# A change to a kernel

A Trainium2 kernel in raw Bass. Each change is traced through the code before it is run; then its result is given, and at the end why.

## The inputs

The reference program's inputs, by name, type and shape:

~~~text
x: float32 [16, 128, 1024]
ctx_4096: float32 [16, 128, 1024]
g_xattn: float32 [2]
g_ffn: float32 [2]
L0_xattn_Wq: float32 [1024, 1024]
L0_xattn_bq: float32 [1024]
L0_xattn_Wk: float32 [1024, 1024]
L0_xattn_bk: float32 [1024]
L0_xattn_Wv: float32 [1024, 1024]
L0_xattn_bv: float32 [1024]
L0_xattn_interference: float32 [16, 4, 4]
L0_xattn_amp: float32 [1]
L0_xattn_Wo: float32 [1024, 1024]
L0_xattn_bo: float32 [1024]
L0_ffn_W: float32 [1024, 1024]
L0_ffn_bias: float32 [1024]
L0_ffn_A: float32 [16, 16, 1024]
L0_ffn_Bf: float32 [16, 1024, 16]
L0_ffn_coeffs: float32 [16]
L0_ffn_scales: float32 [16]
L1_xattn_Wq: float32 [128, 128]
L1_xattn_bq: float32 [128]
L1_xattn_Wk: float32 [128, 128]
L1_xattn_bk: float32 [128]
L1_xattn_Wv: float32 [128, 128]
L1_xattn_bv: float32 [128]
L1_xattn_Wo: float32 [128, 128]
L1_xattn_bo: float32 [128]
L1_ffn_weight: float32 [1024, 1024]
L1_ffn_bias: float32 [1024]
L1_ffn_centroids: float32 [64, 1024]
L1_ffn_assignments: int32 [1024]
~~~

## The kernel

This version passes the check below. Parts that the changes do not touch are left out, as marked.

~~~python
from contextlib import ExitStack
import numpy as np
import concourse.bass as bass
from concourse import mybir
F32 = mybir.dt.float32
F32R = mybir.dt.float32r
BF16 = mybir.dt.bfloat16
I32 = mybir.dt.int32
ALU = mybir.AluOpType
ACT = mybir.ActivationFunctionType
X = mybir.AxisListType.X
P = 128
B = 16
D = 1024
NC = D // P
TOK = B * P
M = 4
HD = 16
HP = 32
UH = 8
NU = D // (UH * HD)
WIN, PADL = 16, 8
TSTEP = P - WIN + 1
NT1 = 9
# ... lines 25 to 31 stand in the diff
    return t + START + 1 - depth
def t_range(i):
    if i == 0:
# ... lines 35 to 40 stand in the diff
    def __init__(self, nc):
        super().__init__()
        self.nc, self.sems = nc, []
        self.callback(self.clear)
    def clear(self):
        self.nc.clear_and_free_semaphores(self.sems)
        self.nc.all_engine_barrier()
def scope(nc, ctx):
    def sb(name, shape, dt=F32):
        return ctx.enter_context(nc.sbuf_tensor(name, shape, dt))
    def ps(name, shape, dt=F32):
        return ctx.enter_context(nc.psum_tensor(name, shape, dt))
    def sem(name):
        ctx.sems.append(nc.alloc_semaphore(name=name))
        return ctx.sems[-1]
    return sb, ps, sem
def begin(eng, *sems):
    for s in sems:
        eng.sem_inc(s, START)
def one_ahead(eng, turns, first, second, started=False):
    if not started:
        first(0, 0)
    with eng.Fori(0, turns // 2 - 1) as i:
# ... lines 64 to 69 left out
def setup(nc, e):
    with Stage(nc) as ctx:
        sb, ps, sem = scope(nc, ctx)
        rep_mask = sb("rep_mask", [P, P])
        perm = sb("perm", [P, P])
        coef = sb("coef", [P, NC, M])
        amp = sb("amp", [P, 1])
        coefs = sb("coefs", [P, NC, M])
        tmp = sb("tmp", [P, NC, P])
# ... lines 79 to 87 stand in the diff
        def _(sp):
            for dst, src in ((e.ident[:], e.i["ident"]), (rep_mask[:], e.i["rep_mask"]), (perm[:], e.i["perm"]),
                             (coef[:], e.i["coef"]), (amp[:], rep(e.i["amp"])),
# ... lines 91 to 96 stand in the diff
            act.activation(e.gate[:], graw[:], ACT.Tanh).then_inc(gate, 1)
        @block.vector
        def _(dve):
            dve.wait_ge(ld, 160)
            dve.tensor_copy(bvr[:], bv[:].unsqueeze(2).to_broadcast([P, NC, P]))
            dve.tensor_scalar(coefs[:], coef[:], amp[:, 0:1], 0.1, ALU.mult, ALU.mult).then_inc(vec, 1)
            dve.wait_ge(vec, 1)
            axm = lambda a: a.rearrange("p (a x m) -> p a x m", a=2, m=2)
            for c in range(NC):
                co = coefs[:, c, :].rearrange("p (m a) -> p a m", a=2).unsqueeze(2).to_broadcast([P, 2, 32, 2])
                dve.tensor_tensor(axm(tmp[:, c, :]), axm(rep_mask[:]), co, ALU.mult).then_inc(vec, 1)
            for c in range(NC):
                dve.wait_ge(vec, 2 + c)
                dve.tensor_tensor(e.fold[:, c, :], tmp[:, c, :], perm[:], ALU.add).then_inc(folded, 1)
# ... lines 111 to 116 left out
            dve.wait_ge(gate, 1)
        @block.tensor
        def _(pe):
            for c in range(NC):
                pe.wait_ge(folded, c + 1)
                pe.matmul(pb[:, 0, 2 * c:2 * c + 2], e.fold[:, c, :], bqk[:, :, c], start=True, stop=True,
                          skip_group_check=True)
                m = pe.matmul(pv[:, c // 4, c % 4 * P:(c % 4 + 1) * P], bvr[:, c, :], e.fold[:, c, :],
                              start=True, stop=True, skip_group_check=True)
            m.then_inc(pe_done, 1)
class FoldedWeight:
    def __init__(self, nc, ctx, e, name, src, scale=1.0, share=None, raw=None):
        sb, ps, sem = scope(nc, ctx)
        self.e, self.src, self.scale = e, src, scale
# ... lines 131 to 138 left out
        self.loaded = [sem(f"{name}_loaded{k}") for k in range(RAW)]
# ... lines 140 to 142 left out
    def load(self, sp):
        w = self.src.rearrange("(o p) c -> o p c", p=P)
        with sp.Fori(0, NC // RAW) as i:
            for k in range(RAW):
                sp.wait_ge(self.folded, free(self.base + RAW * i + k, RAW))
# ... lines 148 to 160 left out
    def _views(self, i, k, h, banks):
        v = banks[:, 2 * (k % 2) + h, :].rearrange("p (c o) -> p c o", c=4)
        at = (slice(None), slice(4 * h, 4 * h + 4), bass.ts(RAW * i + k, P))
        return v, self.hi[at], self.lo[at]
    def split_hi(self, act, banks):
        if not self.base:
            begin(act, self.hi_done)
        with act.Fori(0, NC // RAW) as i:
            for k in range(RAW):
                act.wait_ge(self.folded, done(self.base + RAW * i + k))
                for h in range(2):
                    v, hi, _ = self._views(i, k, h, banks)
# ... lines 173 to 188 left out
        sb, ps, sem = scope(nc, ctx)
        self.src, self.lowrank, self.raw, self.a, self.bt = src, lowrank, raw, a, bt
# ... lines 191 to 198 left out
        self.summed = sem(f"{name}_summed")
    def load_lowrank(self, sp):
        a, bt, co, sc = self.lowrank
        for dst, src in ((self.ce[:, 0, :], co), (self.ce[:, 1, :], sc),
                         (self.bt, bt.rearrange("(k p) n -> p k n", p=P)),
                         (self.a, a.rearrange("(k p) n -> p k n", p=P))):
# ... lines 205 to 252 left out
        sb, ps, sem = scope(nc, ctx)
# ... lines 254 to 257 left out
        self.mark = sb(f"{name}_mark", [P, 1])
# ... lines 259 to 284 left out
class Norm:
    def __init__(self, nc, ctx, name):
        sb, ps, sem = scope(nc, ctx)
# ... lines 288 to 292 left out
        self.mark = sb(f"{name}_mark", [P, 1])
# ... lines 294 to 307 left out
    def run(self, dve, t, k, src, dst):
# ... lines 309 to 315 left out
        dve.tensor_scalar(self.veps[:, k:k + 1], self.mv[:, k, 1:2], 1e-5, None, ALU.add).then_inc(self.step, 1)
        dve.wait_ge(self.root, t + 2)
        return dve.tensor_scalar(dst, src, self.mv[:, k, 0:1], self.rstd[:, k:k + 1], ALU.subtract, ALU.mult)
def project_q(nc, e):
    G = B // 2
    with Stage(nc) as ctx:
        sb, ps, sem = scope(nc, ctx)
        w = FoldedWeight(nc, ctx, e, "wq", e.i["Wq0"], QS)
        ln = Norm(nc, ctx, "qln")
        xin = sb("q_xin", [P, 4, D]); xn = sb("q_xn", [P, 2, D])
        xt = [sb("q_xt_hi", [P, 2, NC, 2 * P], F32R), sb("q_xt_lo", [P, 2, NC, 2 * P], F32R)]
        out = [sb("q_out_hi", [P, 2, 2, NC, P], F32R), sb("q_out_lo", [P, 2, 2, NC, P], F32R)]
        tb = ps("q_tb", [P, 4, 512]); qb = ps("q_qb", [P, 4, 512])
        x_in = [sem(f"q_x_in{k}") for k in range(4)]
        normed = sem("q_normed"); turned = sem("q_turned"); xhi = sem("q_xhi"); xlo = sem("q_xlo")
        mm = sem("q_mm"); qhi = sem("q_qhi"); qlo = sem("q_qlo")
        q_out = [sem(f"q_q_out{s}") for s in range(2)]
        block = ctx.enter_context(nc.Block())
        by_batch = lambda a: a.rearrange("p (b t) -> p b t", b=2)
        @block.sync
        def _(sp):
            begin(sp, *q_out)
            def load(g, s, i):
                for k in range(2):
                    sp.wait_ge(normed, free(2 * g + k, 4))
                    sp.dma_start(xin[:, 2 * s + k, :], e.i["x"][2 * g + k]).then_inc(x_in[2 * s + k], 16)
            def store(g, s, i):
                sp.wait_ge(qlo, done(NC * g + NC - 1))
# ... lines 344 to 350 stand in the diff
            load(1, 1, 0)
            staggered(sp, G, 2, [(2, load), (0, store)], started=(load,))
            for k in range(2):
                sp.wait_ge(q_out[k], 64 * (G // 2) + START)
        @block.gpsimd
        def _(pool):
            ln.pool(pool, G)
        @block.vector
        def _(dve):
            begin(dve, normed, xlo, qlo)
            def normalise(g, s, i):
                for k in range(2):
                    dve.wait_ge(x_in[2 * s + k], 16 * i + 16)
                    dve.wait_ge(turned, free(2 * g + k))
                    ln.run(dve, 2 * g + k, k, xin[:, 2 * s + k, :], xn[:, k, :]).then_inc(normed, 1)
            def turned_lo(g, s, i):
                for k in range(2):
                    dve.wait_ge(xhi, done(2 * g + k))
                    for h in range(2):
                        at = (slice(None), s, slice(4 * h, 4 * h + 4), slice(k * P, (k + 1) * P))
                        a = dve.tensor_tensor(xt[1][at], tb[:, 2 * k + h, :].rearrange("p (c t) -> p c t", c=4),
                                              xt[0][at].bitcast(F32), ALU.subtract)
                    a.then_inc(xlo, 1)
            def outputs(g, s, first):
                for o in range(first, first + NC // 2):
                    dve.wait_ge(qhi, done(NC * g + o))
                    dve.scalar_tensor_tensor(out[1][:, s, :, o, :], by_batch(qb[:, o % 4, 0:2 * P]),
                                             e.bqf[:, o:o + 1], out[0][:, s, :, o, :].bitcast(F32),
                                             ALU.add, ALU.subtract).then_inc(qlo, 1)
# ... lines 380 to 382 left out
        def _(act):
            begin(act, xhi, qhi)
            def turned_hi(g, s, i):
                for k in range(2):
                    act.wait_ge(turned, done(2 * g + k))
# ... lines 388 to 390 left out
                    a.then_inc(xhi, 1)
            def outputs(g, s, i, first):
                if first == 0:
                    act.wait_ge(q_out[s], 64 * i + START)
                for o in range(first, first + NC // 2):
                    act.wait_ge(mm, done(NC * g + o))
# ... lines 397 to 401 left out
        def _(pe):
            begin(pe, turned, mm)
            def weights():
                w.fold(pe, qb)
                w.ready(pe)
            def turn(g, s, i):
                for k in range(2):
                    pe.wait_ge(normed, done(2 * g + k))
                    pe.wait_ge(xlo, free(2 * g + k))
                    for c in range(NC):
                        m = pe.transpose(tb[:, 2 * k + c // 4, c % 4 * P:(c % 4 + 1) * P],
                                         xn[:, k, c * P:(c + 1) * P], e.ident[:])
                    m.then_inc(turned, 1)
            def product(g, s, first):
                pe.wait_ge(xlo, done(2 * g + 1))
                for o in range(first, first + NC // 2):
                    pe.wait_ge(qlo, free(NC * g + o, 4))
                    three_passes(pe, qb[:, o % 4, 0:2 * P],
                                 lambda x, c: (w.hi, w.lo)[x][:, c, o * P:(o + 1) * P],
                                 lambda y, c: xt[y][:, s, c, :], range(NC)).then_inc(mm, 1)
            staggered(pe, G, 2, [(0, lambda g, s, i: product(g, s, 0)), (1, turn),
                                 (0, lambda g, s, i: product(g, s, NC // 2))], between=weights)
def project_kv(nc, e):
    G = B // 2
    with Stage(nc) as ctx:
        sb, ps, sem = scope(nc, ctx)
# ... lines 428 to 433 left out
        k_lo = sb("kv_k_lo", [P, 2, NC, P], F32R)
        k_hi = raw[:, 2:4, :].rearrange("p b (o t) -> p b o t", o=NC).bitcast(F32R)
        kb = ps("kv_kb", [P, 4, 512]); vb = ps("kv_vb", [P, 4, 512])
        c_in = sem("kv_c_in"); chi = sem("kv_chi"); clo = sem("kv_clo"); mm = sem("kv_mm")
        khi = sem("kv_khi"); klo = sem("kv_klo"); vmm = sem("kv_vmm"); vdone = sem("kv_vdone")
        k_out = sem("kv_k_out"); v_out = [sem(f"kv_v_out{s}") for s in range(2)]
        block = ctx.enter_context(nc.Block())
        ctx_t = e.i["ctxT"].rearrange("(c p) t -> p c t", p=P)
        by_batch = lambda a: a.rearrange("p (b t) -> p b t", b=2)
        @block.sync
        def _(sp):
            begin(sp, k_out, *v_out)
            def load(g, s, i):
                sp.wait_ge(clo, free(g, 1))
                sp.dma_start(cin[:], ctx_t[:, :, bass.ts(g, 2 * P)]).then_inc(c_in, 16)
# ... lines 449 to 458 stand in the diff
                    sp.dma_start(e.v0[2 * g + k], vout[:, k, :]).then_inc(v_out[k], 16)
            load(0, 0, 0)
            wk.load(sp)
# ... lines 462 to 468 stand in the diff
        def _(dve):
            begin(dve, clo, klo, vdone)
            def inputs(g, s):
                dve.wait_ge(chi, done(g))
                dve.tensor_tensor(ct[1][:, s], cin[:], ct[0][:, s].bitcast(F32), ALU.subtract).then_inc(clo, 1)
            def outputs(g, s):
                for o in range(NC):
                    dve.wait_ge(khi, done(NC * g + o))
                    dve.scalar_tensor_tensor(k_lo[:, :, o, :], by_batch(kb[:, o % 4, 0:2 * P]), e.bkf[:, o:o + 1],
                                             k_hi[:, :, o, :].bitcast(F32), ALU.add, ALU.subtract).then_inc(klo, 1)
                for k in range(2):
                    dve.wait_ge(v_out[k], 16 * g + START)
                    for h in range(2):
                        dve.wait_ge(vmm, done(4 * g + 2 * k + h))
                        dve.tensor_tensor(vout[:, k, h * 512:(h + 1) * 512], vb[:, 2 * k + h, :],
                                          e.bvf[:, h * 512:(h + 1) * 512], ALU.add).then_inc(vdone, 1)
# ... lines 485 to 487 left out
            one_ahead(dve, G, inputs, outputs, started=True)
        @block.scalar
        def _(act):
            begin(act, chi, khi)
            def inputs(g, s):
                act.wait_ge(c_in, 16 * g + 16)
# ... lines 494 to 500 stand in the diff
                                   bias=e.bkf[:, o:o + 1]).then_inc(khi, 1)
            inputs(0, 0)
            wk.split_hi(act, kb)
            wv.split_hi(act, kb)
            one_ahead(act, G, inputs, outputs, started=True)
        @block.tensor
        def _(pe):
            begin(pe, mm, vmm)
# ... lines 509 to 511 left out
            def product(g, s):
                pe.wait_ge(clo, done(g))
                for o in range(NC):
                    pe.wait_ge(klo, free(NC * g + o, 4))
                    three_passes(pe, kb[:, o % 4, 0:2 * P],
                                 lambda x, c: (wk.hi, wk.lo)[x][:, c, o * P:(o + 1) * P],
                                 lambda y, c: ct[y][:, s, c, :], range(NC)).then_inc(mm, 1)
                for k in range(2):
                    for h in range(2):
                        pe.wait_ge(vdone, free(4 * g + 2 * k + h, 4))
                        three_passes(pe, vb[:, 2 * k + h, :],
                                     lambda x, c: ct[x][:, s, c, k * P:(k + 1) * P],
                                     lambda y, c: (wv.hi, wv.lo)[y][:, c, h * 512:(h + 1) * 512],
                                     range(NC)).then_inc(vmm, 1)
# ... lines 526 to 532 stand in the diff
        for lead, f in stages:
            place = s + lead
            if place < 0 or (last and place >= per_loop) or (s < 0 and f in started):
                continue
            turn = i + 1 if place >= per_loop else i
            f(per_loop * turn + place % per_loop, place % per_loop, turn)
# ... lines 539 to 544 stand in the diff
    turns = units // per_loop
    with eng.Fori(0, turns - 1) as i:
        for s in range(per_loop):
            step(i, s, False)
    for s in range(per_loop):
        step(turns - 1, s, True)
class Units:
    def __init__(self, layer):
        self.layer = layer
        self.per_batch = NU if layer == 0 else NT1
        self.per_loop = 2 * self.per_batch
# ... lines 556 to 561 left out
def attend(nc, e, layer, w=None):
    un = Units(layer)
    n = f"a{layer}_"
    with Stage(nc) as ctx:
        sb, ps, sem = scope(nc, ctx)
        if layer == 0:
            pairs, length = 16, P
        else:
            pairs, length = 4, D
        qs = sb(n + "qs", [P, 2, pairs, length], F32R)
        ks = sb(n + "ks", [P, 2, pairs, length], F32R)
        heads = 64 if layer == 0 else UH * NT1
        vraw = sb(n + "vraw", [P, 2, heads, HD])
        vpad = sb(n + "vpad", [P, 2, heads, HP])
        nmax = sb(n + "nmax", [P, 2, UH])
        probs = sb(n + "probs", [P, 2, UH, P])
        pt = sb(n + "pt", [P, 2, UH * P])
        osb = sb(n + "osb", [P, 2, 2 * P])
        rinv = sb(n + "rinv", [P, 2, UH])
        att = sb(n + "att", [P, 2, un.per_batch * P])
        stores = 1 if layer == 0 else 5
        mark = sb(n + "mark", [P, 1])
# ... lines 584 to 592 left out
        s_bank = ps(n + "s_bank", [P, 4, 512]); t_bank = ps(n + "t_bank", [P, 2, 512])
        o_bank = ps(n + "o_bank", [P, 1, 512]); b_bank = ps(n + "b_bank", [P, 1, 512])
        v_zeroed = sem(n + "v_zeroed"); const = sem(n + "const")
        qk_in = [sem(n + f"qk_in{k}") for k in range(2)]
        v_in = [sem(n + f"v_in{k}") for k in range(2)]
        v_ready = sem(n + "v_ready")
        scored = sem(n + "scored"); maxed = sem(n + "maxed"); expd = sem(n + "expd")
        turned = sem(n + "turned"); ev_dve = sem(n + "ev_dve"); ev_act = sem(n + "ev_act")
        valued = sem(n + "valued"); ev_o = sem(n + "ev_o"); back = sem(n + "back")
        inv = sem(n + "inv"); padmax = sem(n + "padmax"); normed = sem(n + "normed")
        out_sem = [sem(n + f"out{k}") for k in range(2)]
        block = ctx.enter_context(nc.Block())
        upb = un.per_batch
        def twice(a):
            return a.rearrange("r p x -> (r p) x").unsqueeze(1).to_broadcast([64, 2, a.shape[2]])
# ... lines 608 to 612 left out
        def _(sp):
# ... lines 614 to 617 left out
            def load_half(u, s, i):
                if s % 4:
                    return
                h, b = s // 4 % 2, 2 * i + s // NU
                sp.wait_ge(scored, done(u - 5))
                part = slice(h * pairs * P, (h + 1) * pairs * P)
                sp.dma_start(qs[:, h].rearrange("p s t -> p (s t)").bitcast(F32),
                             twice(e.q0[b][:, :, part])).then_inc(qk_in[h], 16)
                sp.dma_start(ks[:, h].rearrange("p s t -> p (s t)").bitcast(F32),
                             e.k0[b][:, :, part].rearrange("r j x -> (r j) x")).then_inc(qk_in[h], 16)
# ... lines 628 to 635 left out
            def load_values(u, s, i):
                if s % upb:
                    return
                slot, b = s // upb, 2 * i + s // upb
                sp.wait_ge(v_ready, free(b))
                flat = vraw[:, slot].rearrange("p h d -> p (h d)")
                if layer == 0:
                    sp.dma_start(flat, e.v0[b]).then_inc(v_in[slot], 16)
                else:
                    rows = e.v1[b]
                    windows = bass.AP(rows.tensor, rows.offset, [[P, P], [TSTEP * P, NT1 - 1], [1, P]])
                    sp.dma_start(flat[:, 0:(NT1 - 1) * P], windows).then_inc(v_in[slot], 16)
                    sp.dma_start(flat[:, (NT1 - 1) * P:], rows[D - P:D, :]).then_inc(v_in[slot], 16)
# ... lines 649 to 722 left out
            def value_out(u, s, i):
                m, k = un.rows(s), s % 2
                dve.wait_ge(valued, done(u))
                dve.wait_ge(back, free(u))
                dve.tensor_copy(osb[:, k, :].rearrange("p (g t) -> p g t", g=2)[:, :, 0:m],
                                o_bank[:, 0, 0:2 * P].rearrange("p (g t) -> p g t", g=2)[:, :, 0:m]).then_inc(ev_o, 1)
# ... lines 729 to 753 left out
            def exponential(u, s, i):
                m, k = un.rows(s), s % 2
                act.wait_ge(maxed, done(u))
                act.wait_ge(turned, free(u))
                if un.edge(s) is not None:
                    act.activation(epad[0:m, un.edge(s), :], low[0:m, un.edge(s), :], ACT.Exp)
                for h in range(UH):
                    a = act.activation(probs[0:m, k, h, :], scores(s)[0:m, h, :], ACT.Exp,
                                       bias=nmax[0:m, k, h:h + 1])
                a.then_inc(expd, 1)
# ... lines 764 to 805 left out
            def turn(u, s, i):
                m, k = un.rows(s), s % 2
                pe.wait_ge(expd, done(u))
                pe.wait_ge(ev_dve, free(u, 1))
                pe.wait_ge(ev_act, free(u, 1))
                for h in range(UH):
                    a = pe.transpose(t_bank[:, h // 4, h % 4 * P:h % 4 * P + m], probs[0:m, k, h, :],
                                     e.ident[0:m, 0:m])
                a.then_inc(turned, 1)
# ... lines 815 to 829 left out
            def turn_back(u, s, i):
                m, k = un.rows(s), s % 2
                pe.wait_ge(ev_o, done(u))
                pe.wait_ge(normed, free(u, 1))
                for g in range(2):
                    a = pe.transpose(b_bank[0:m, 0, g * P:(g + 1) * P], osb[:, k, g * P:g * P + m], e.ident[:])
                a.then_inc(back, 1)
            staggered(pe, B * upb, un.per_loop, [(4, score), (2, turn), (1, value), (0, turn_back)])
def gemm(nc, e, name, w, src, resid, gate, bias, dst, mask=None):
# ... lines 839 to 841 left out
        sb, ps, sem = scope(nc, ctx)
        if ln_on:
            ln = Norm(nc, ctx, n + "ln")
        xin = sb(n + "xin", [P, 4, D])
        rows = sb(n + "rows", [P, 4, D])
        xt = [sb(n + "xt_hi", [P, 2, NC, P], F32R), sb(n + "xt_lo", [P, 2, NC, P], F32R)]
# ... lines 848 to 850 left out
        bias_in = sem(n + "bias_in"); masked = sem(n + "masked")
        x_in = [sem(n + f"x_in{k}") for k in range(4)]
        ready = sem(n + "ready") if ln_on else None
        turned = sem(n + "turned"); xhi = sem(n + "xhi"); xlo = sem(n + "xlo"); mm = sem(n + "mm")
        based = sem(n + "based"); gated = sem(n + "gated"); summed = sem(n + "res_added")
        out_sem = [sem(n + f"out{k}") for k in range(2)]
        block = ctx.enter_context(nc.Block())
# ... lines 858 to 868 left out
            def store(t, s, i):
                sp.wait_ge(summed, done(t))
                sp.dma_start(dst[t], out[:, s % 2, :]).then_inc(out_sem[s % 2], 16)
# ... lines 872 to 880 left out
            def _(pool):
                ln.pool(pool, B // 2)
# ... lines 883 to 923 left out
        def _(act):
            begin(act, xhi)
            def turned_hi(t, s, i):
                k = s % 2
                act.wait_ge(turned, done(t))
                act.wait_ge(mm, free(t))
                act.activation(xt[0][:, k].rearrange("p (a c) t -> p a (c t)", a=2),
                               tb[:, 2 * k:2 * k + 2, :], ACT.Copy).then_inc(xhi, 1)
            staggered(act, B, 4, [(0, turned_hi)])
# ... lines 933 to 935 left out
            def turn(t, s, i):
                if ln_on:
                    pe.wait_ge(ready, done(t))
                else:
                    pe.wait_ge(x_in[s], 16 * loads * (i + 1))
                pe.wait_ge(xlo, free(t))
                for c in range(NC):
                    m = pe.transpose(tb[:, 2 * (s % 2) + c // 4, c % 4 * P:(c % 4 + 1) * P],
                                     rows[:, s % 2 if ln_on else s, c * P:(c + 1) * P], e.ident[:])
                m.then_inc(turned, 1)
# ... lines 946 to 959 left out
        sb, ps, sem = scope(nc, ctx)
# ... lines 961 to 966 left out
        xin = sb("f0_xin", [P, 4, D]); rows = sb("f0_rows", [P, 2, D])
        xt = [sb("f0_xt_hi", [P, 2, NC, P], F32R), sb("f0_xt_lo", [P, 2, NC, P], F32R)]
# ... lines 969 to 972 left out
        tb, gb, pb, vb = banks[:, 0:2, :], banks[:, 2:4, :], banks[:, 4:6, :], banks[:, 6:8, :]
        w_in = sem("p1_w_in"); scaled = sem("p1_scaled"); bias_in = sem("f0_bias_in")
        x_in = [sem(f"f0_x_in{k}") for k in range(4)]; c_in = [sem(f"p1_c_in{k}") for k in range(2)]
        ready = sem("f0_ready"); turned = sem("f0_turned"); xhi = sem("f0_xhi"); xlo = sem("f0_xlo")
        mm = sem("f0_mm"); based = sem("f0_based"); summed = sem("f0_res_added")
        normed = sem("p1_normed"); pmm = [sem("p1_qmm"), sem("p1_kmm")]; hi = [sem("p1_qhi"), sem("p1_khi")]
# ... lines 979 to 981 left out
        block = ctx.enter_context(nc.Block())
        halves = lambda a: a.rearrange("p (a b) -> p a b", a=2)
        gate = e.gate[:, 2:3]
# ... lines 985 to 988 left out
            def load_x(t, s, i):
                sp.wait_ge(summed, free(2 * t + 1, 8))
                sp.dma_start(xin[:, s, :], e.x1[t]).then_inc(x_in[s], 16)
# ... lines 992 to 998 left out
                def store(t, s, i):
                    sp.wait_ge(lo[j], done(t))
                    for c in range(2 + 2 * j):
                        sp.dma_start(dram[t][:, c, :],
                                     qk[j][c % 2][:, s % 2, :].bitcast(F32)).then_inc(qk_out[j][s % 2], 16)
# ... lines 1004 to 1027 left out
        def _(pool):
            ln1.start(pool)
            ln2.start(pool)
            staggered(pool, B, 4, [(3, lambda t, s, i: ln1.pool_tile(pool, t, s % 2)),
                                   (1, lambda t, s, i: ln2.pool_tile(pool, t, s % 2))])
# ... lines 1033 to 1050 left out
            def output(h):
                def run(t, s, i):
                    k, part = s % 2, slice(h * 512, h * 512 + 512)
                    dve.wait_ge(mm, done(2 * t + h))
                    dve.wait_ge(based, t + 1)
                    dve.wait_ge(x_out[k], 16 * (2 * i + s // 2) + START)
                    dve.scalar_tensor_tensor(x2[:, k, part], gb[:, h, :], gate, xin[:, s, part],
                                             ALU.mult, ALU.add).then_inc(summed, 1)
                return run
# ... lines 1060 to 1110 left out
            def turn(t, s, i):
                pe.wait_ge(ready, done(t))
                pe.wait_ge(xlo, free(t, 1))
                for c in range(NC):
                    m = pe.transpose(tb[:, c // 4, c % 4 * P:(c % 4 + 1) * P],
                                     rows[:, s % 2, c * P:(c + 1) * P], e.ident[:])
                m.then_inc(turned, 1)
            def product(h):
                def run(t, s, i):
                    if h == 0:
                        pe.wait_ge(xlo, done(t))
                    pe.wait_ge(summed, free(2 * t + h))
                    three_passes(pe, gb[:, h, :], lambda x, c: xt[x][:, s % 2, c, :],
                                 lambda y, c: (w.hi, w.lo)[y][:, c, h * 512:(h + 1) * 512],
                                 range(NC)).then_inc(mm, 1)
                return run
# ... lines 1127 to 1151 left out
def select(nc, e, w):
    with Stage(nc) as ctx:
        sb, ps, sem = scope(nc, ctx)
# ... lines 1155 to 1166 left out
        w_in = sem("se_w_in"); prep = sem("se_prep")
        a_in_sem = [sem(f"se_a_in{k}") for k in range(4)]; x2_in = [sem(f"se_x2_in{k}") for k in range(4)]
        a_turned = sem("se_a_turned"); a_out = sem("se_a_out"); o_mm = sem("se_o_mm"); o_out = sem("se_o_out")
        summed = sem("se_summed"); normed = sem("se_normed"); x_turned = sem("se_x_turned")
        x_out = sem("se_x_out"); logit = sem("se_logit"); lowed = sem("se_lowed"); expd = sem("se_expd")
        small = sem("se_small"); lows = sem("se_lows"); chosen = sem("se_chosen"); fin = sem("se_fin"); fin_pe = sem("se_fin_pe")
        out_sem = [sem(f"se_out{k}") for k in range(2)]
        block = ctx.enter_context(nc.Block())
# ... lines 1175 to 1190 left out
            def store(t, s, place, i):
                sp.wait_ge(summed, done(t))
                sp.dma_start(e.x3[t], x3[:, s, :]).then_inc(out_sem[s], 16)
# ... lines 1194 to 1197 left out
        def _(pool):
            ln.start(pool)
            w.start(pool)
            with pool.Fori(0, B // 2) as i:
                w.load(pool, i)
                for k in range(2):
                    ln.pool_tile(pool, 2 * i + k, k)
                    (w.split_lo if k else w.split_hi)(pool, i)
# ... lines 1206 to 1249 left out
        def _(act):
            begin(act, a_out, o_out, x_out, expd)
            act.wait_ge(prep, 2)
            def attention_out(t, s, place, i):
                act.wait_ge(a_turned, done(t))
                act.wait_ge(o_mm, free(t))
                act.activation(halves(att_t[:, s, :]), ab[:], ACT.Copy).then_inc(a_out, 1)
            def projected(t, s, place, i):
                act.wait_ge(o_mm, done(t))
                act.wait_ge(summed, free(t))
                act.activation(halves(delta[:, s, :]), ob[:], ACT.Identity, bias=gbo[:],
                               scale=e.gate[:, 1:2]).then_inc(o_out, 1)
            def rows_out(t, s, place, i):
                act.wait_ge(x_turned, done(t))
                act.wait_ge(logit, free(t))
                act.activation(xt[:, s].rearrange("p (a c) t -> p a (c t)", a=2), xb[:], ACT.Copy).then_inc(x_out, 1)
            def exponential(t, s, place, i):
                act.wait_ge(lowed, done(t))
                act.activation(ex[:, s, :], lb[:, 0, 0:NCL], ACT.Exp, bias=low[:, s, 1:2],
                               scale=10.0).then_inc(expd, 1)
            batches(act, [(3, projected), (4, attention_out), (2, rows_out), (1, exponential)])
        @block.tensor
        def _(pe):
# ... lines 1273 to 1286 left out
            def turn_rows(t, s, place, i):
                pe.wait_ge(normed, done(t))
                pe.wait_ge(x_out, free(t, 1))
                for c in range(NC):
                    m = pe.transpose(xb[:, c // 4, c % 4 * P:(c % 4 + 1) * P], xn[:, s, c * P:(c + 1) * P],
                                     e.ident[:])
                m.then_inc(x_turned, 1)
            def logits(t, s, place, i):
                pe.wait_ge(x_out, done(t))
                pe.wait_ge(expd, free(t, 1))
                for c in range(NC):
                    m = pe.matmul(lb[:, 0, 0:NCL], xt[:, s, c, :], cent[:, c, :], start=(c == 0), stop=(c == NC - 1))
                m.then_inc(logit, 1)
            batches(pe, [(3, project), (4, turn_attention), (2, turn_rows), (1, logits)])
            pe.wait_ge(chosen, done(B - 1))
            pe.matmul(cb[0:NCL, 0, 0:1], seen[:], ones[:], start=True, stop=True).then_inc(fin_pe, 1)
            pe.wait_ge(fin, 1)
            for h in range(2):
# ... lines 1305 to 1314 stand in the diff
        e.row_mask = scope(nc, ctx)[0]("row_mask", [P, D])
        select(nc, e, w)
        gemm(nc, e, "f1", w, None, e.x3, lambda t: e.token_gate[:, bass.ds(t, 1)], e.i["bf1"], e.out,
             mask=e.row_mask[:])
def program(nc, ins, out, stages=99):
    e = Env()
    e.i = ins
    dram = lambda name, shape, dt=F32: nc.dram_tensor(name, shape, dt).ap()
    e.q0 = dram("q0", [B, 32, 2, 32 * P]); e.k0 = dram("k0", [B, 32, 4, 32 * P])
    e.v0 = dram("v0", [B, P, D])
    e.att0 = dram("att0", [B, P, D])
    e.x1 = dram("x1", [B, P, D]); e.x2 = dram("x2", [B, P, D]); e.x3 = dram("x3", [B, P, D])
    e.q1 = dram("q1", [B, 32, 2, 4 * D]); e.k1 = dram("k1", [B, 32, 4, 4 * D])
    e.v1 = dram("v1", [B, D, P]); e.att1 = dram("att1", [B, D, P])
    with ExitStack() as ctx:
        sb, ps, sem = scope(nc, ctx)
        e.ident = sb("ident_sb", [P, P]); e.fold = sb("fold", [P, NC, P])
        e.gate = sb("gate", [P, 4])
# ... lines 1333 to 1338 left out
def layout(x, ctx_4096, g_xattn, g_ffn, L0_xattn_Wq, L0_xattn_bq, L0_xattn_Wk, L0_xattn_bk, L0_xattn_Wv, L0_xattn_bv,
# ... lines 1340 to 1343 left out
    part, free_ = np.arange(P)[:, None], np.arange(P)[None, :]
# ... lines 1345 to 1399 left out
~~~

## The check

Each version is built for the chip and then run in the instruction-level simulator with its race detector on. The run must end, and the outputs must be finite and agree with the reference within bounds. A version can fail by a data race, a semaphore race, a deadlock, NaN or inf, wrong values, a read of memory that it has not written, or a refusal by the build. The simulator fills memory that was never written with NaN and refuses most reads of bytes that still belong to an earlier tile.

## Change 1, to the kernel above

~~~diff
--- before.py
+++ after.py
@@ -25,7 +25,7 @@
 NCL = 64
 QS = 0.25
 RAW = 4
-START = 16
+START = 32
 def done(t):
     return t + START + 1
 def free(t, depth=2):
@@ -35,6 +35,7 @@
         return 0, PADL + TSTEP, 0
     t0 = PADL + TSTEP * i
     return t0, min(TSTEP, D - t0), min(t0 - PADL, D - P)
+K_ROWS = ((0, slice(1, 16)), (0, slice(17, 32)), (1, slice(0, 32)), (2, slice(0, 32)), (3, slice(0, 32)))
 class Env:
     pass
 class Stage(ExitStack):
@@ -79,9 +80,11 @@
         bqk = sb("bqk", [P, 2, NC]); bv = sb("bv", [P, NC])
         bvr = sb("bvr", [P, NC, P])
         graw = sb("graw", [P, 4])
+        unit = sb("unit", [P, D])
         pb = ps("pb", [P, 2, 512])
         pv = ps("pv", [P, 2, 512])
         ld = sem("su_ld"); vec = sem("su_vec"); pe_done = sem("su_pe"); gate = sem("su_gate"); folded = sem("su_folded")
+        unit_set = sem("su_unit_set"); unit_out = sem("su_unit_out")
         block = ctx.enter_context(nc.Block())
         rep = lambda a: a.partition_broadcast(P)
         @block.sync
@@ -91,6 +94,12 @@
                              (bqk[:, 0, :], e.i["bq0"]), (bqk[:, 1, :], e.i["bk0"]), (bv[:], e.i["bv0"]),
                              (graw[:, 0:2], rep(e.i["g_xattn"])), (graw[:, 2:4], rep(e.i["g_ffn"]))):
                 sp.dma_start(dst, src).then_inc(ld, 16)
+            sp.wait_ge(unit_set, 1)
+            sp.dma_start(e.k0[:, 0:32:16, 0, :], unit[:]).then_inc(unit_out, 16)
+            sp.wait_ge(unit_out, 16)
+        @block.gpsimd
+        def _(pool):
+            pool.memset(unit[:], 1.0).then_inc(unit_set, 1)
         @block.scalar
         def _(act):
             act.wait_ge(ld, 160)
@@ -344,7 +353,7 @@
                 for b in range(2):
                     for part in range(2):
                         sp.dma_start(e.q0[2 * g + b][:, part, :],
-                                     out[part][:, s, b].rearrange("p o t -> p (o t)").bitcast(F32)
+                                     out[1 - part][:, s, b].rearrange("p o t -> p (o t)").bitcast(F32)
                                      ).then_inc(q_out[s], 16)
             load(0, 0, 0)
             w.load(sp)
@@ -449,10 +458,9 @@
             def store_k(g, s, i):
                 sp.wait_ge(klo, done(NC * g + NC - 1))
                 for b in range(2):
-                    for j in range(4):
-                        sp.dma_start(e.k0[2 * g + b][:, j, :],
-                                     (k_hi, k_lo)[j % 2][:, b].rearrange("p o t -> p (o t)").bitcast(F32)
-                                     ).then_inc(k_out, 16)
+                    for j, r in K_ROWS:
+                        src = (k_lo, k_hi)[j % 2][4 * r.start:4 * r.stop, b].rearrange("p o t -> p (o t)")
+                        sp.dma_start(e.k0[2 * g + b][r, j, :], src.bitcast(F32)).then_inc(k_out, 16)
             def store_v(g, s, i):
                 for k in range(2):
                     sp.wait_ge(vdone, 2 * (2 * g + k) + 2 + START)
@@ -462,7 +470,7 @@
             wv.load(sp)
             load(1, 1, 0)
             staggered(sp, G, 2, [(2, load), (0, store_k), (0, store_v)], started=(load,))
-            sp.wait_ge(k_out, 128 * G + START)
+            sp.wait_ge(k_out, 160 * G + START)
             for k in range(2):
                 sp.wait_ge(v_out[k], 16 * G + START)
         @block.vector
@@ -494,7 +502,7 @@
                 act.wait_ge(vmm, 4 * g - 4 + START)
                 act.activation(ct[0][:, s], cin[:], ACT.Copy).then_inc(chi, 1)
             def outputs(g, s):
-                act.wait_ge(k_out, 128 * g + START)
+                act.wait_ge(k_out, 160 * g + START)
                 for o in range(NC):
                     act.wait_ge(mm, done(NC * g + o))
                     act.activation(k_hi[:, :, o, :], by_batch(kb[:, o % 4, 0:2 * P]), ACT.Identity,
@@ -526,7 +534,7 @@
             with pe.Fori(0, G // 2) as i:
                 for s in range(2):
                     product(2 * i + s, s)
-def staggered(eng, units, per_loop, stages, between=None, at=0, started=()):
+def staggered(eng, units, per_loop, stages, between=None, at=0, started=(), opening=None):
     top = max(lead for lead, _ in stages)
     assert top <= per_loop
     def step(i, s, last):
@@ -539,6 +547,8 @@
     for s in range(-top, 0):
         if between and s == at:
             between()
+        if opening:
+            opening(s)
         step(0, s, False)
     if between and at == 0:
         between()
@@ -1305,10 +1315,243 @@
                 m = pe.matmul(ob[:, h, :], sel[:], onehot[:, h * 512:(h + 1) * 512], start=True, stop=True)
             m.then_inc(fin_pe, 1)
 def attention0(nc, e):
+    G, L = 4, 7
+    N = B * NU
+    pairs = 16
     with Stage(nc) as ctx:
-        w = EarlyWeight(nc, ctx, "wo", e.i["WoT0"])
-        attend(nc, e, 0, w)
-        gemm(nc, e, "wo", w, e.att0, e.i["x"], lambda t: e.gate[:, 0:1], e.i["bo0"], e.x1)
+        sb, ps, sem = scope(nc, ctx)
+        w = [sb("wo_hi", [P, NC, D], F32R), sb("wo_lo", [P, NC, D], F32R)]
+        qs = sb("a0_qs", [P, 4, pairs, P], F32R)
+        ks = sb("a0_ks", [P, 4, pairs, P], F32R)
+        vraw = sb("a0_vraw", [P, D])
+        vpad = sb("a0_vpad", [P, 2, 64, HP])
+        nmax = sb("a0_nmax", [P, 2, UH * G])
+        nrow = sb("a0_nrow", [UH * G, 2, P], F32R)
+        pt = sb("a0_pt", [P, 2, UH, P])
+        osb = sb("a0_osb", [P, 2, 2, P])
+        rinv = sb("a0_rinv", [P, 2, UH])
+        att = sb("a0_att", [P, 2, P])
+        xt = [sb("wo_xt_hi", [P, 2, P], F32R), sb("wo_xt_lo", [P, 2, P], F32R)]
+        xin = sb("wo_xin", [P, 2, D])
+        gbias = sb("wo_gbias", [P, D])
+        wraw = sb("wo_raw", [P, RAW, D])
+        mark = sb("a0_mark", [P, 1])
+        s_bank = ps("a0_s_bank", [P, 2, 512]); st_bank = ps("a0_st_bank", [P, 2, 512])
+        o_bank = ps("a0_o_bank", [P, 1, 512]); b_bank = ps("a0_b_bank", [P, 1, 512])
+        gb = ps("wo_gb", [P, 2, 512])
+        zeroed = sem("a0_zeroed"); bias_in = sem("wo_bias_in"); scaled = sem("wo_scaled")
+        w_in = [sem(f"wo_w_in{k}") for k in range(RAW)]; whi = sem("wo_whi"); wlo = sem("wo_wlo")
+        qk_in = [sem(f"a0_qk_in{k}") for k in range(4)]
+        v_in = sem("a0_v_in"); v_ready = sem("a0_v_ready")
+        scored = sem("a0_scored"); maxed = sem("a0_maxed"); turned = sem("a0_turned"); rowed = sem("a0_rowed")
+        shift_in = [sem(f"a0_shift_in{k}") for k in range(2)]
+        st_done = sem("a0_st_done"); expd = sem("a0_expd"); valued = sem("a0_valued"); ev_o = sem("a0_ev_o")
+        back = sem("a0_back"); inv = sem("a0_inv"); normed = sem("a0_normed")
+        tposed = sem("wo_tposed"); xhi = sem("wo_xhi"); xlo = sem("wo_xlo"); mm = sem("wo_mm")
+        x_in = [sem(f"wo_x_in{k}") for k in range(2)]; based = sem("wo_based"); summed = sem("wo_summed")
+        out_sem = [sem(f"wo_out{k}") for k in range(2)]
+        block = ctx.enter_context(nc.Block())
+        b_cols = slice(0, 2 * P); n_cols = slice(2 * P, 3 * P); t_cols = slice(3 * P, 4 * P)
+        def twice(a):
+            return a.rearrange("r p x -> (r p) x").unsqueeze(1).to_broadcast([64, 2, a.shape[2]])
+        def group_last(s):
+            return s % G == G - 1
+        @block.sync
+        def _(sp):
+            begin(sp, *out_sem)
+            sp.dma_start(gbias[:], e.i["bo0"].partition_broadcast(P)).then_inc(bias_in, 16)
+            def load_half(u, s, i):
+                if s % G:
+                    return
+                slot, b = s // G, 2 * i + s // NU
+                sp.wait_ge(st_done, done(u - 13))
+                part = slice(slot % 2 * pairs * P, (slot % 2 + 1) * pairs * P)
+                sp.dma_start(qs[:, slot].rearrange("p s t -> p (s t)").bitcast(F32),
+                             twice(e.q0[b][:, :, part])).then_inc(qk_in[slot], 16)
+                sp.dma_start(ks[:, slot].rearrange("p s t -> p (s t)").bitcast(F32),
+                             e.k0[b][:, :, part].rearrange("r j x -> (r j) x")).then_inc(qk_in[slot], 16)
+            def load_values(u, s, i):
+                if s % NU == 0:
+                    b = 2 * i + s // NU
+                    sp.wait_ge(v_ready, free(b, 1))
+                    sp.dma_start(vraw[:], e.v0[b]).then_inc(v_in, 16)
+            def load_x(u, s, i):
+                if s % NU == 0:
+                    k = s // NU
+                    sp.wait_ge(out_sem[k], 16 * i + START)
+                    sp.dma_start(xin[:, k, :], e.i["x"][2 * i + k]).then_inc(x_in[k], 16)
+            def store(u, s, i):
+                if s % NU == NU - 1:
+                    k = s // NU
+                    sp.wait_ge(summed, done(2 * (2 * i + k) + 1))
+                    sp.dma_start(e.x1[2 * i + k], xin[:, k, :]).then_inc(out_sem[k], 16)
+            def load_weights(s):
+                r = s + NC
+                if r >= 0:
+                    if r >= RAW:
+                        sp.wait_ge(wlo, r - RAW + 1)
+                    sp.dma_start(wraw[:, r % RAW, :], e.i["WoT0"][r * P:(r + 1) * P, :]).then_inc(w_in[r % RAW], 16)
+            staggered(sp, N, 16, [(0, store), (16, load_half), (14, load_values), (6, load_x)], opening=load_weights)
+            for k in range(2):
+                sp.wait_ge(out_sem[k], 16 * (B // 2) + START)
+        @block.gpsimd
+        def _(pool):
+            pool.memset(mark[:], 0.0)
+            pool.memset(vpad[:], 0.0).then_inc(zeroed, 1)
+            pool.wait_ge(zeroed, 1)
+            pool.memset(vpad[:, :, :, HD:HD + 1], 1.0).then_inc(zeroed, 1)
+            pool.wait_ge(zeroed, 2)
+            begin(pool, v_ready)
+            pool.wait_ge(scaled, 1)
+            with pool.Fori(0, B // 2) as i:
+                for k in range(2):
+                    b = 2 * i + k
+                    pool.wait_ge(v_in, 16 * (b + 1))
+                    pool.wait_ge(valued, NU * (b - 1) + START)
+                    pool.wait_ge(v_ready, free(b, 1))
+                    pool.tensor_tensor(mark[:], mark[:], mark[:], ALU.mult)
+                    pool.tensor_copy(vpad[:, k, :, 0:HD].rearrange("p (m x) d -> p m x d", m=4),
+                                     vraw[:].rearrange("p (x d m) -> p m x d", d=HD, m=4)).then_inc(v_ready, 1)
+                    pool.wait_ge(x_in[k], 16 * (i + 1))
+                    pool.tensor_tensor(xin[:, k, :], xin[:, k, :], gbias[:], ALU.add).then_inc(based, 1)
+        @block.vector
+        def _(dve):
+            begin(dve, maxed, normed, xlo, summed)
+            dve.wait_ge(bias_in, 16)
+            dve.tensor_scalar(gbias[:], gbias[:], e.gate[:, 0:1], None, ALU.mult).then_inc(scaled, 1)
+            def maximum(u, s, i):
+                dve.wait_ge(scored, done(u))
+                to = nmax[:, s // G % 2, :].rearrange("p (a x) -> p a x", a=2)[:, :, 4 * (s % G):4 * (s % G) + 4]
+                dve.tensor_reduce(to, s_bank[:].rearrange("p b (h x) -> p b h x", h=4), X, ALU.max,
+                                  negate=True).then_inc(maxed, 1)
+            def rows_lo(u, s, i):
+                dve.wait_ge(xhi, done(u))
+                dve.tensor_tensor(xt[1][:, s % 2, :], b_bank[:, 0, t_cols], xt[0][:, s % 2, :].bitcast(F32),
+                                  ALU.subtract).then_inc(xlo, 1)
+            def divide(u, s, i):
+                k = s % 2
+                dve.wait_ge(back, done(u))
+                o = b_bank[:, 0, b_cols].rearrange("p (h d) -> p h d", d=HP)
+                dve.reciprocal(rinv[:, k, :], o[:, :, HD]).then_inc(inv, 1)
+                dve.wait_ge(inv, u + 1)
+                dve.tensor_tensor(att[:, k, :].rearrange("p (h d) -> p h d", d=HD), o[:, :, 0:HD],
+                                  rinv[:, k, :].unsqueeze(2).to_broadcast([P, UH, HD]), ALU.mult).then_inc(normed, 1)
+            def output(u, s, i):
+                if s % NU != NU - 1:
+                    return
+                k = s // NU
+                dve.wait_ge(mm, done(u))
+                dve.wait_ge(based, 2 * i + k + 1)
+                for h in range(2):
+                    part = slice(h * 512, h * 512 + 512)
+                    dve.scalar_tensor_tensor(xin[:, k, part], gb[:, h, :], e.gate[:, 0:1], xin[:, k, part],
+                                             ALU.mult, ALU.add).then_inc(summed, 1)
+            def weights_lo(s):
+                r = s + NC
+                if r >= 0:
+                    dve.wait_ge(whi, r + 1)
+                    dve.tensor_tensor(w[1][:, r, :], wraw[:, r % RAW, :], w[0][:, r, :].bitcast(F32),
+                                      ALU.subtract).then_inc(wlo, 1)
+            staggered(dve, N, 16, [(L + 3, maximum), (1, rows_lo), (2, divide), (0, output)], opening=weights_lo)
+        @block.scalar
+        def _(act):
+            begin(act, expd, ev_o, xhi)
+            def shift(u, s, i):
+                if not group_last(s):
+                    return
+                g, k = 4 * i + s // G, s // G % 2
+                nth = 2 * i + s // G // 2
+                act.wait_ge(turned, g + 1)
+                act.wait_ge(shift_in[k], 16 * nth)
+                act.activation(nrow[:, k, :], b_bank[0:UH * G, 0, n_cols], ACT.Copy).then_inc(rowed, 1)
+                act.wait_ge(rowed, g + 1)
+                act.dma_start(qs[0:65:64, s // G, :, :].bitcast(F32), nrow[:, k, :].bitcast(F32)).then_inc(shift_in[k], 16)
+            def exponential(u, s, i):
+                act.wait_ge(st_done, done(u))
+                act.wait_ge(valued, free(u))
+                act.activation(pt[:, s % 2], st_bank[:].rearrange("p b (h x) -> p (b h) x", h=4), ACT.Exp).then_inc(expd, 1)
+            def rows_hi(u, s, i):
+                act.wait_ge(tposed, u + 1)
+                act.wait_ge(mm, free(u))
+                act.activation(xt[0][:, s % 2, :], b_bank[:, 0, t_cols], ACT.Copy).then_inc(xhi, 1)
+            def value_out(u, s, i):
+                act.wait_ge(valued, done(u))
+                act.wait_ge(back, free(u))
+                act.activation(osb[:, s % 2], o_bank[:, 0, 0:2 * P].rearrange("p (g t) -> p g t", g=2),
+                               ACT.Copy).then_inc(ev_o, 1)
+            def weights_hi(s):
+                r = s + NC
+                if r >= 0:
+                    act.wait_ge(w_in[r % RAW], 16 * (r // RAW + 1))
+                    act.activation(w[0][:, r, :], wraw[:, r % RAW, :], ACT.Copy).then_inc(whi, 1)
+            staggered(act, N, 16, [(4, exponential), (L + 2, shift), (3, value_out), (1, rows_hi)], opening=weights_hi)
+        @block.tensor
+        def _(pe):
+            begin(pe, scored, st_done, valued, back, mm)
+            pe.wait_ge(zeroed, 2)
+            def turn_max(u, s, i):
+                if group_last(s):
+                    pe.wait_ge(maxed, done(u))
+                    pe.wait_ge(normed, done(u - L - 1))
+                    pe.transpose(b_bank[0:UH * G, 0, n_cols], nmax[:, s // G % 2, :], e.ident[:]).then_inc(turned, 1)
+            def score(u, s, i):
+                slot = s // G
+                if s % G == 0:
+                    pe.wait_ge(qk_in[slot], 32 * (i + 1))
+                pe.wait_ge(maxed, free(u, 1))
+                for j in range(4):
+                    for half in range(2):
+                        at = slice(64 * half, 64 * half + 64)
+                        a = pe.matmul(s_bank[:, half, j * P:(j + 1) * P], qs[at, slot, 4 * (s % G) + j, :],
+                                      ks[at, slot, 4 * (s % G) + j, :], start=True, stop=True, skip_group_check=True)
+                a.then_inc(scored, 1)
+            def score_t(u, s, i):
+                slot = s // G
+                if s % G == 0:
+                    pe.wait_ge(shift_in[slot % 2], 16 * (2 * i + slot // 2 + 1))
+                pe.wait_ge(expd, free(u, 1))
+                for j in range(4):
+                    for half in range(2):
+                        at = slice(64 * half, 64 * half + 64)
+                        a = pe.matmul(st_bank[:, half, j * P:(j + 1) * P], ks[at, slot, 4 * (s % G) + j, :],
+                                      qs[at, slot, 4 * (s % G) + j, :], start=True, stop=True, skip_group_check=True)
+                a.then_inc(st_done, 1)
+            def value(u, s, i):
+                if s % NU == 0:
+                    pe.wait_ge(v_ready, done(2 * i + s // NU))
+                pe.wait_ge(expd, done(u))
+                pe.wait_ge(ev_o, free(u, 1))
+                for half in range(2):
+                    for j in range(4):
+                        a = pe.matmul(o_bank[32 * j:32 * j + 32, 0, half * P:half * P + P],
+                                      vpad[:, s // NU, UH * (s % NU) + 2 * j + half, :], pt[:, s % 2, 4 * half + j, :],
+                                      start=True, stop=True, skip_group_check=True)
+                a.then_inc(valued, 1)
+            def turn(u, s, i):
+                pe.wait_ge(normed, done(u))
+                turned_with = s + L + 1
+                ended = isinstance(i, int) and 16 * i + turned_with >= N
+                if group_last(turned_with) and not ended:
+                    pe.wait_ge(rowed, 4 * i + turned_with // G + 1)
+                pe.transpose(b_bank[:, 0, t_cols], att[:, s % 2, :], e.ident[:]).then_inc(tposed, 1)
+            def turn_back(u, s, i):
+                pe.wait_ge(ev_o, done(u))
+                pe.wait_ge(xlo, done(u - 1))
+                for g in range(2):
+                    a = pe.transpose(b_bank[:, 0, g * P:(g + 1) * P], osb[:, s % 2, g, :], e.ident[:])
+                a.then_inc(back, 1)
+            def product(u, s, i):
+                c, k = s % NU, s % 2
+                pe.wait_ge(xlo, done(u))
+                for y, x in ((0, 0), (1, 0), (0, 1)):
+                    for h in range(2):
+                        if c == 0 and x == y == 0:
+                            pe.wait_ge(summed, done(2 * (2 * i + s // NU) - 2 + h))
+                        m = pe.matmul(gb[:, h, :], xt[x][:, k, :], w[y][:, c, h * 512:(h + 1) * 512],
+                                      start=c == 0 and x == y == 0, stop=c == NU - 1 and x == 1)
+                m.then_inc(mm, 1)
+            staggered(pe, N, 16, [(L + 3, score), (4, score_t), (L + 2, turn_max), (3, value), (1, turn),
+                                  (0, product), (2, turn_back)], between=lambda: pe.wait_ge(wlo, NC))
 def select_ffn1(nc, e):
     with Stage(nc) as ctx:
         w = EarlyWeight(nc, ctx, "f1", e.i["WfT1"])
~~~

### Trace

1. Hunks.
- `START` 16→32: every `done`, `free`, `begin`.
- `K_ROWS`: five row ranges of `e.k0`.
- `setup`: `unit` [P, D], `unit_set`, `unit_out`; ones stored to `e.k0[:, 0:32:16, 0, :]`.
- `project_q` store: hi/lo swapped in `e.q0`.
- `store_k`: five DMAs per batch; `k_out` waits 128→160.
- `staggered`: `opening` hook.
- `attention0`: rewritten, with `s_bank`, `st_bank`, `o_bank`, `b_bank`, `gb` and new semaphores.

2. `START`. Deepest lookback is `done(u - 13)` at u=0: 20, met by the initial 32. `k_out`: 2×5×16=160 per g, matching both waits.

3. `e.k0` layout. `e.k0[b]` is [32, 4, 4096]; 128 partitions × 1024 fill 32 rows × 4096, four partitions per row, matching `4 * r.start:4 * r.stop`. The ones are 16×2×4096 = 128×1024 elements, equal to `unit`. Rows 0 and 16 of j=0 get ones, `K_ROWS` writes the rest; `sp.wait_ge(unit_out, 16)` precedes the stage barrier. In `ks`, "(r j)" puts r=0,j=0 on partition 0 and r=16,j=0 on partition 64, the partitions `qs[0:65:64]` names. In `qs`, `twice` maps (r p)×2 to partition 4r+2p+c, so partition 0 is part 0, now q_lo, against j=0, k_lo. The row given up is a lo×lo term. Partition 4r+1 is q_lo×k_hi, 4r+2 q_hi×k_lo, 4r+3 q_hi×k_hi. All needed terms remain. In `score`, partition 0 adds q_lo×1 to the scores, a small constant per query row that only moves the shift.

4. Space. SBUF per partition in KiB: w 64, qs 32, ks 32, vraw 4, vpad 16, pt 8, wraw 16, xin 8, gbias 4, osb 2, att 1, xt 2, nrow 1, about 190.3; the outer `ident`, `fold` add 4.5, and the remaining outer tensors are left out, so no total forms. PSUM: 2+2+1+1+2 = 8 banks.

5. Shift layout. `nmax` column is a×16 + 4(s%G) + j with a=half; after the transpose `nrow` partition = half×16 + pair. The DMA destination is two partitions × 16 pairs × 128, equal to 32×128 in that order. Both sides are bitcast to F32, so no cast on the ACT queue.

6. Step order. At step T a stage with lead l handles unit T+l. PE: score(T+10), score_t(T+4), turn_max(T+9), value(T+3), turn(T+1), product(T), turn_back(T+2). DVE: maximum(T+10), rows_lo(T+1), divide(T+2), output(T). ACT: exponential(T+4), shift(T+9), value_out(T+3), rows_hi(T+1). Cycle? turn(T+1) needs `normed` of T+1, from divide at T−1, after turn_back at T−1, after value_out(T+1) at T−2. product(T) needs rows_lo(T) at T−1. turn_back(T+2) needs `xlo` done(T+1): rows_lo at T, after rows_hi at T, after turn at T and `mm` free(T+1)=done(T−1). All point backwards. Opening: `between` runs after the negative steps; `wlo` reaches 8 at s=−1. `load_weights` r≥4 waits `wlo` r−3 from an earlier step. SP `load_half` with lead 16 handles units 0,4,8,12 in the prologue: done(−13..−1) ≤ 32, met. Unit 16 waits done(3): score_t(3), at PE step −1. No deadlock.

7. `b_bank`, one bank, three column ranges. The Trainium skill, "PSUM — Partial Sum Buffer", states that two engines on one bank × quadrant collide even at disjoint columns, reads included. Accesses in step T:
- turn_max (u=T+9, PE write) waits `normed` done(u−8)=done(T+1): divide(T+1) finished. rows_hi/rows_lo(T) finished before turn_back(T+1) through `xlo` done(T).
- shift read (ACT) waits `turned` g+1.
- turn(T+1) waits `normed` done(T+1), and `rowed`: s is the place of T+1, `turned_with` = place of T+9, value g+1 for that group. At T=−6 (unit 3) no turn exists; at T=−2, unit 7, turn(−1) is skipped; the next write is turn(0) at T=−1, `turned_with`=8, not last, so no `rowed` wait there.
Is shift(7) ordered before turn(0)? turn(0) waits `normed` done(0) ← divide(0) ← turn_back(0), at PE step −2, which itself writes `b_bank`. turn_back(0) waits `ev_o` done(0) and `xlo` done(−1)=32, the initial value. value_out(0) runs at ACT step −3, before shift(7) at ACT step −2. So at PE step −2: turn_max(7) writes, value(1), then turn_back(0) writes columns 0:256 on all 128 partitions with no wait on `rowed`. value(1) waits `expd` done(1) (ACT step −3) and `ev_o` done(0) (step −3). score_t(2) waits `expd` done(1). Nothing PE waits on comes after shift(7). ACT's copy of `b_bank[0:32, 0, n_cols]` can therefore overlap turn_back(0), and divide(0)'s DVE read of the same bank and quadrant 0.

8. Other trips of step 7. T=−6: turn_max(3) and shift(3); next PE write is turn_max(7) at −2. score_t(0) at −4 waits `shift_in[0]` 16, which follows `rowed` 1. Closed. T=2: turn(3), `turned_with`=11, waits `rowed` 3, met only after shift(11); turn_back(4) follows, and waits `xlo` done(3). Closed. Last: T+9=127, turn(119): final turn i=7, s=7, `turned_with`=15, 127<128, `rowed` 32. Closed. Only T=−2 is left open: its turn is skipped by `place < 0`, and there no other wait takes its place.

9. `qs` slot. shift's DMA overwrites partitions 0, 64 after `turned` ← `maxed` done(u) ← `scored` done(u), so the four scores of the group have read it. Reload of unit u waits `st_done` done(u−13), the last score_t of the slot's previous group (u−16..u−13), which waited for `shift_in`. `nrow[k]` reuse waits `shift_in[k]` 16·nth. `nmax[k]` rewrite by maximum(8) at step −2: follows score(8), issued after turn_max(3) at −6 and after score_t(0)'s `shift_in` wait at −4. Closed by `maximum(8)`'s own wait for `scored` done(8).

10. Other banks. `s_bank`: `maxed` free(u,1); halves in different row tiles go to different banks. `st_bank`: `expd` free(u,1). `o_bank`: `ev_o` free(u,1); `pt` reuse `valued` free(u). `gb`: product c=0 waits `summed` done(2b−2+h), the previous batch's output h; output waits `mm` done(u).

11. Values and rows. `vraw` reload waits `v_ready` free(b,1); `vpad[k]` waits `valued` NU(b−1)+START, the end of batch b−2. `xin[k]`: load waits `out_sem[k]`, pool adds after `x_in`, DVE waits `based`, store waits `summed` done(2b+1). In SP order load_x(b) for unit 8b at step 8b−6 follows store(b−2) at step 8b−9. `att[k]` rewrite by divide(u+2) follows turn_back(u+2) ← `xlo` done(u+1) ← turn(u+1), after turn(u). `rinv` ordered by `inv`. `xt[1]` rewrite follows `xhi`, which waits `mm` free(u).

12. Weighing. Counts, layout and values hold where printed; the SBUF total and `Stage` internals of other stages are unseen. The one gap found is in the prologue: ACT's read of `b_bank` in shift(7) has no semaphore path to PE's turn_back(0) write or DVE's divide(0) read in the same bank and quadrant. The missing order holds on every schedule; columns are disjoint, so it is reported only as a bank conflict. The forecast is a data race on `b_bank`.

Verdict before the run: it fails with a data race (chance of passing: 30 in 100).

### Result

The version failed with a data race.

~~~text
PsumBankConflict: PSUM bank conflict (core 0): Activation READ(a0_b_bank) and the earlier PE WRITE(a0_b_bank) both use PSUM bank 5, partitions 0-31, and nothing orders them: the earlier instruction is PE instruction #4292 and engine Activation is only synchronized with PE instructions through #4282.
Prior Instruction I-5279 :  PE Matmult out=[dt.float32@a0_b_bank_set+128:[[512, 128], [1, 128]]] in=[dt.float32@ident_sb_set:[[128, 128], [1, 128]], dt.float32@a0_osb_set+128:[[512, 128], [1, 128]]] start_tensor_calc=True stop_tensor_calc=True is_transpose=True tile_size=(128, 128) tile_position=(0, 0)  update:S[a0_back]++1
Current Instruction I-4705 : ACT Activation wait:S[a0_shift_in1]>=0 out=[dt.float32r@a0_nrow_set+128:[[256, 32], [1, 128]]] in=[dt.float32@a0_b_bank_set+256:[[512, 32], [1, 128]], 0, 1, 0] func=ActivationFunctionType.Copy  update:S[a0_rowed]++1
~~~

## Trying a fix

Step 7 found it: PE #4292 is the second transpose of `turn_back(0)`, I-4705 is `shift(7)`, and Activation is synchronized with PE only through #4282. The repair here is to order `turn_back(0)` after `rowed` 2, since the `turn` carrying that wait is skipped; this also covers `divide(0)`.

~~~diff
--- before.py
+++ after.py
@@ -1537,4 +1537,6 @@
             def turn_back(u, s, i):
                 pe.wait_ge(ev_o, done(u))
+                if isinstance(u, int) and u == 0:
+                    pe.wait_ge(rowed, 2)
                 pe.wait_ge(xlo, done(u - 1))
                 for g in range(2):
~~~

The wait puts `turn_back(0)` after the copy in `shift(7)`, and `divide(0)` follows through `back`. No cycle arises: `shift(7)` needs `turned` 2, which `turn_max(7)` raises earlier in the same PE step, and `exponential(2)` needs only `score_t(2)`, also earlier. Later groups keep their guard in `turn`. What remains is a second fault hidden so far, such as wrong values, so a pass is likely. Chance of passing: 83 in 100.

The patched version passed the check.

The run confirms that the conflict is gone; the patched version was not run on a chip. The wait, at unit 0 alone, cures the fault and gives up the overlap of `turn_back(0)` with the copy in `shift(7)`. The forecast's "`exponential(2)` needs only `score_t(2)`" is false: it also waits for `valued` done(0), which value(0) raises at PE step −3, so no cycle follows.

## Why change 1 failed

Two engines must not use one bank × quadrant unordered, even at disjoint columns: the message applies that rule, and the Trainium skill, "PSUM — Partial Sum Buffer", states it. Before the change the printed `turn` wrote `t_bank` and `turn_back` wrote `b_bank`, behind its own wait for `normed` free(u,1). The change put the `shift` columns beside them in `b_bank`. On a chip an overlap raises `PSUM_COLLISION` and can give the reader wrong data, by that page; not run.

The trace in hindsight. The forecast was right, and step 7 decided it. One clause of step 7 is false: it calls turn(0) at T=−1 the next write after turn_max(7), but turn_back(0) writes the bank first, at T=−2, as the step itself goes on to find. Its second pair, shift(7) against divide(0), is closed in the patched version through `back`. Step 4 left the SBUF total open because outer tensors are left out; the version built, so the space fits. Steps 3 and 5, on layout, and step 6, on deadlock, are borne out in the simulator by the patched version, which differs only in the added wait.

To carry over. Where a wait in one stage of a staggered loop also protects a later stage's access to a shared buffer or PSUM bank, run the opening and closing steps by hand and check each step in which that stage is skipped while the later one runs. Two engines' accesses to disjoint columns of one bank and quadrant still need an order by semaphores, which may pass through a third engine.
